# A change to a kernel

A Trainium2 kernel in Tile. Each change is traced through the code before it is run; then its result is given, and at the end why.

## The inputs

The reference program's inputs, by name, type and shape:

~~~text
L0_attn_a_x: float32 [8, 512, 128]
L0_attn_a_time_maa_x: float32 [128]
L0_attn_a_time_maa_w: float32 [128]
L0_attn_a_time_maa_k: float32 [128]
L0_attn_a_time_maa_v: float32 [128]
L0_attn_a_time_maa_r: float32 [128]
L0_attn_a_time_maa_g: float32 [128]
L0_attn_a_time_maa_w1: float32 [128, 160]
L0_attn_a_time_maa_w2: float32 [5, 32, 128]
L0_attn_a_time_decay: float32 [128]
L0_attn_a_time_decay_w1: float32 [128, 64]
L0_attn_a_time_decay_w2: float32 [64, 128]
L0_attn_a_time_faaaa: float32 [16, 8]
L0_attn_a_W_r: float32 [128, 128]
L0_attn_a_W_k: float32 [128, 128]
L0_attn_a_W_v: float32 [128, 128]
L0_attn_a_W_g: float32 [128, 128]
L0_attn_a_W_o: float32 [128, 128]
L0_attn_a_ln_gamma: float32 [128]
L0_attn_a_ln_beta: float32 [128]
L0_attn_b_Wq: float32 [128, 128]
L0_attn_b_Wk: float32 [128, 128]
L0_attn_b_Wv: float32 [128, 128]
L0_attn_b_Wo: float32 [128, 128]
L0_attn_b_Wqp: float32 [128, 128]
L0_attn_b_Wkp: float32 [128, 128]
L0_attn_b_lambda_raw: float32 [16]
L0_ffn_router_w: float32 [8, 128]
L0_ffn_w1: float32 [8, 256, 128]
L0_ffn_w2: float32 [8, 128, 256]
~~~

## The kernel

This version passes the check below.

~~~python
import math
from contextlib import ExitStack
import concourse.bass as bass
import concourse.tile as tile
from concourse import mybir
from concourse._compat import with_exitstack
FP = mybir.dt.float32
FR = mybir.dt.float32r
BF = mybir.dt.bfloat16
U32 = mybir.dt.uint32
AF = mybir.ActivationFunctionType
ALU = mybir.AluOpType
AX = mybir.AxisListType
PSUM = bass.MemoryType.PSUM
B, T, C = 8, 512, 128
H, K = 16, 8
NT = T // 128
E, F = 8, 256
LN_EPS = 1e-5
GN_EPS = 1e-5 * 8**2
AMP_EPS = 1e-6
SCALE = 1.0 / math.sqrt(K)
PI = 3.1415925
MASKED = -1e30
LOWEST = -3e38
ROUND = 2.0**23
TRIG, LOGS, GELU = "silu_and_others", "natural_log_exp_and_others", "gelu_and_others"
PAIR = 2
TILES = PAIR * T * 2 // 128 + E - 1
COLS = dict(ident=128, tie=64, mean=128, iota=TILES + 1, which=2, reset=E * PAIR * NT)
MIX_COLS = dict(sel=64, block=128, center=128, pmean=128)
BF_COLS = dict(mask=T, before=128, ones=128)
def columns(table):
    at, n = {}, 0
    for name, w in table.items():
        at[name] = slice(n, n + w)
        n += w
    return at, n
@with_exitstack
def hybrid_layer_kernel(
    ctx: ExitStack,
    tc: tile.TileContext,
    x: bass.AP,
    vecs: bass.AP,
    maa_w1: bass.AP,
    maa_w2: bass.AP,
    dec_w1: bass.AP,
    dec_w2: bass.AP,
    w_rkvgo: bass.AP,
    w_attn: bass.AP,
    w_ao: bass.AP,
    router: bass.AP,
    experts: bass.AP,
    consts: bass.AP,
    mix_consts: bass.AP,
    bf_consts: bass.AP,
    out: bass.AP,
    qk_dram: bass.AP,
    mv_dram: bass.AP,
    av_dram: bass.AP,
    xs0_dram: bass.AP,
    xs1_dram: bass.AP,
    ys0_dram: bass.AP,
    ys1_dram: bass.AP,
):
    nc = tc.nc
    xs_dram, ys_dram = (xs0_dram, xs1_dram), (ys0_dram, ys1_dram)
    V, G, A, PE, SP = nc.vector, nc.gpsimd, nc.scalar, nc.tensor, nc.sync
    cp = ctx.enter_context(tc.tile_pool(name="const", bufs=1))
    me = ctx.enter_context(tc.tile_pool(name="moe", bufs=1))
    at = ctx.enter_context(tc.tile_pool(name="feat", bufs=1))
    pe_ = ctx.enter_context(tc.tile_pool(name="pe", bufs=3, space=PSUM))
    def const(name, shape, src=None, dtype=FP, eng=None, pool=None):
        t = (pool or cp).tile(shape, dtype, tag=name, name=name)
        if src is not None:
            (eng or SP).dma_start(t, src)
        return t
    def bank(name, pool=None, tag="e"):
        return (pool or pe_).tile([128, T], FP, tag=tag, name=name)
    xb = [cp.tile([128, NT, C], FP, tag=f"x{b}", name=f"x{b}") for b in range(B)]
    def load_x(b):
        SP.dma_start(xb[b], x[b].rearrange("(t p) c -> p t c", p=128))
    load_x(0)
    cols, n_cols = columns(COLS)
    cst = const("cst", [128, n_cols], consts, eng=A)
    ident, head_mean = cst[:, cols["ident"]], cst[:, cols["mean"]]
    vec = const("vec", [128, 11], vecs, eng=A)
    maa_x, maa_f, decay, u = vec[:, 0:1], vec[:, 1:6], vec[:, 6:7], vec[:, 7:8]
    gamma, beta, lam_c = vec[:, 8:9], vec[:, 9:10], vec[:, 10:11]
    rwt = const("rwt", [128, E], router)
    wv = const("wv", [128, C], w_attn[:, 4 * C : 5 * C])
    wao = const("wao", [128, C], w_ao)
    bcols, n_bcols = columns(BF_COLS)
    in_bf = const("in_bf", [128, n_bcols], dtype=BF)
    def filled(name, shape, value):
        t = const(name, shape)
        G.memset(t, value)
        return t
    neg_half = filled("neg_half", [128, NT], -0.5)
    euler = filled("euler", [128, PAIR * NT], math.e)
    ones = filled("ones", [128, 1], 1.0)
    amp_eps = filled("amp_eps", [128, 1], AMP_EPS)
    gn_eps = filled("gn_eps", [128, 1], GN_EPS)
    wah = const("wah", [128, 4 * C], dtype=FR)
    wal = const("wal", [128, 4 * C], dtype=FR)
    with tc.tile_pool(name="parts", bufs=1) as pp:
        wa = const("wa", [128, 4 * C], w_attn[:, 0 : 4 * C], pool=pp)
        V.tensor_copy(wah, wa)
        V.tensor_tensor(wal, wa, wah.bitcast(FP), ALU.subtract)
        fb = const("fb", [128, n_bcols], bf_consts, pool=pp)
        V.tensor_copy(in_bf, fb)
        zero = const("zero", [128, C], pool=pp)
        G.memset(zero, 0.0)
        for i in range(2):
            SP.dma_start(
                xs_dram[i].rearrange("(j p) c -> p j c", p=128), zero.unsqueeze(1).to_broadcast([128, TILES, C])
            )
    visit = dict(table=None, load=None, acts=[])
    def follows(ins, before):
        tc.add_manual_dep(
            ins, before.name,
            mybir.DependencyInfo(mybir.DependencyClass.NoSync, mybir.DependencyReason.DATA),
            reason="activation tables",
        )
    def act(table, *args, **kw):
        if table != visit["table"]:
            load = A.preload_act_table_set(table).ins
            for ins in [visit["load"]] * (visit["load"] is not None) + visit["acts"]:
                follows(load, ins)
            visit.update(table=table, load=load, acts=[])
        ins = A.activation(*args, **kw).ins
        follows(ins, visit["load"])
        visit["acts"].append(ins)
    act(GELU, lam_c, lam_c, AF.Tanh)
    G.tensor_scalar(lam_c, lam_c, -0.25, None, ALU.mult)
    G.tensor_scalar(gamma, gamma, -0.25, None, ALU.mult)
    G.tensor_scalar(beta, beta, 0.5, None, ALU.mult)
    def normalized(b, pool, tag="xn", bufs=1):
        def tile_(name, shape, bufs=1):
            return pool.tile([128, NT, *shape], FP, tag=tag + name, name=tag + name, bufs=bufs)
        st, mv, rs, xn = tile_("st", [6]), tile_("mv", [2]), tile_("rs", []), tile_("", [C], bufs)
        for t in range(NT):
            V.bn_stats(st[:, t, :], xb[b][:, t, :])
        for t in range(NT):
            V.bn_aggr(mv[:, t, :], st[:, t, :])
        G.tensor_scalar(rs, mv[:, :, 1], LN_EPS, None, ALU.add)
        G.tensor_tensor(rs, rs, neg_half, ALU.pow)
        for t in range(NT):
            V.tensor_scalar(
                xn[:, t, :], xb[b][:, t, :], mv[:, t, 0:1], rs[:, t : t + 1], ALU.subtract, ALU.mult
            )
        return xn
    def transposed(xn, p):
        for t in range(NT):
            PE.transpose(p[:, t * 128 : (t + 1) * 128], xn[:, t, :], ident)
        return p
    def product(p, wh, wl, xh, xl):
        PE.matmul(p, wh, xh, start=True, stop=False)
        PE.matmul(p, wh, xl, start=False, stop=False)
        PE.matmul(p, wl, xh, start=False, stop=True)
    def run(*lists):
        n = max(map(len, lists), default=0)
        done = [0] * len(lists)
        for i in range(n):
            for k, steps in enumerate(lists):
                while done[k] * n < (i + 1) * len(steps):
                    steps[done[k]]()
                    done[k] += 1
    def last_of_pool():
        return next(
            i for i in reversed(nc.cur_bb.bb.instructions)
            if i.engine == mybir.EngineType.Pool and "Tensor" in type(i).__name__
        )
    group_of = [0]
    def moe(bs, last):
        turn = group_of[0] % 2
        group_of[0] += 1
        xs, ys = xs_dram[turn], ys_dram[turn]
        TT = NT * len(bs)
        n_tiles = TT * 2 + E - 1
        w = {"xn": []}
        def small(name, shape, dtype=FP, bufs=1):
            return me.tile([128, *shape], dtype, tag=f"{name}{len(shape)}", name=name, bufs=bufs)
        lg = small("lg", [PAIR * NT, E], bufs=2)[:, 0:TT]
        def norm(k):
            xn = normalized(bs[k], me, "xg", 2)
            w["xn"].append(xn)
            xnt = me.tile([128, T], FP, tag="xgt", name="xgt")
            A.copy(xnt, transposed(xn, bank("pt")))
            pl = bank("pl")
            for t in range(NT):
                PE.matmul(
                    pl[:, t * E : (t + 1) * E], xnt[:, t * 128 : (t + 1) * 128], rwt, start=True, stop=True
                )
            V.tensor_copy(lg[:, k * NT : (k + 1) * NT], pl[:, : NT * E].rearrange("p (t e) -> p t e", e=E))
        def rank():
            other = lg.unsqueeze(2).to_broadcast([128, TT, E, E])
            own = lg.unsqueeze(3).to_broadcast([128, TT, E, E])
            front = small("front", [PAIR * NT, E, E], BF)[:, 0:TT]
            level = small("level", [PAIR * NT, E, E], BF)[:, 0:TT]
            V.tensor_tensor(level, other, own, ALU.is_equal)
            V.tensor_tensor(front, other, own, ALU.is_gt)
            flat = level.rearrange("p t e f -> p t (e f)")
            G.tensor_tensor(flat, flat, cst[:, cols["tie"]].unsqueeze(1).to_broadcast([128, TT, E * E]), ALU.mult)
            G.tensor_tensor(front, front, level, ALU.add)
            ahead = small("ahead", [PAIR * NT, E])[:, 0:TT]
            V.tensor_reduce(ahead, front, AX.X, ALU.add)
            w["sel"] = sel = small("sel", [2, PAIR * NT, E])[:, :, 0:TT]
            V.tensor_tensor(
                sel, ahead.unsqueeze(1).to_broadcast([128, 2, TT, E]),
                cst[:, cols["which"]].unsqueeze(2).unsqueeze(3).to_broadcast([128, 2, TT, E]), ALU.is_equal,
            )
            w["m"] = m = small("m", [E, PAIR * NT], BF)[:, :, 0:TT]
            V.tensor_tensor(m.rearrange("p e t -> p t e"), sel[:, 0], sel[:, 1], ALU.add)
        def place():
            sel, m = w["sel"], w["m"]
            p = bank("pp")
            before, total = (
                p[:, i * E * TT : (i + 1) * E * TT].rearrange("p (e t) -> p e t", e=E) for i in range(2)
            )
            PE.matmul(before, in_bf[:, bcols["before"]], m, start=True, stop=True)
            PE.matmul(total, in_bf[:, bcols["ones"]], m, start=True, stop=True)
            sums = small("sums", [E, PAIR * NT])[:, :, 0:TT]
            reset = cst[:, cols["reset"]].rearrange("p (e t) -> p e t", e=E)[:, :, 0:TT]
            V.tensor_copy(sums, total)
            incl = small("incl", [E, PAIR * NT])[:, :, 0:TT]
            for e in range(E):
                V.tensor_tensor_scan(incl[:, e, :], reset[:, e, :], sums[:, e, :], 0.0, ALU.mult, ALU.add)
            ends = small("ends", [3, E])
            V.tensor_scalar(ends[:, 0], incl[:, :, TT - 1], 1.0 / 128, 63.5 / 128, ALU.mult, ALU.add)
            V.tensor_scalar(ends[:, 0], ends[:, 0], ROUND, ROUND, ALU.add, ALU.subtract)
            V.tensor_tensor_scan(
                ends[:, 1], ones.to_broadcast([128, E]), ends[:, 0], 0.0, ALU.mult, ALU.add
            )
            V.tensor_tensor(ends[:, 2], ends[:, 1], ends[:, 0], ALU.subtract)
            V.tensor_tensor(incl, incl, sums, ALU.subtract)
            V.scalar_tensor_tensor(
                incl, ends[:, 2].unsqueeze(2).to_broadcast([128, E, TT]), 128.0, incl, ALU.mult, ALU.add
            )
            V.tensor_tensor(incl, incl, before, ALU.add)
            own = small("own", [2, PAIR * NT, E])[:, :, 0:TT]
            slot = incl.rearrange("p e t -> p t e").unsqueeze(1).to_broadcast([128, 2, TT, E])
            V.tensor_tensor(own, sel, slot, ALU.mult)
            at_ = small("at", [2, PAIR * NT])[:, :, 0:TT]
            V.tensor_reduce(at_, own, AX.X, ALU.add)
            w["slot"] = slots = small("slots", [2, PAIR * NT], U32, bufs=2)[:, :, 0:TT]
            V.tensor_copy(slots, at_)
            of = small("of", [TILES, E])[0:1, 0:n_tiles]
            V.tensor_tensor(
                of, ends[0:1, 1].unsqueeze(1).to_broadcast([1, n_tiles, E]),
                cst[0:1, cols["iota"]][:, 0:n_tiles].unsqueeze(2).to_broadcast([1, n_tiles, E]), ALU.is_le,
            )
            tile_of = small("tile_of", [TILES])[0:1, 0:n_tiles]
            V.tensor_reduce(tile_of, of, AX.X, ALU.add)
            w["expert"] = expert = small("expert", [TILES], U32, bufs=2)[0:1, 0:n_tiles]
            V.tensor_scalar(expert, tile_of, E - 1.0, None, ALU.min)
        def weigh():
            sel = w["sel"]
            own = small("own", [2, PAIR * NT, E])[:, :, 0:TT]
            V.tensor_tensor(own, sel, lg.unsqueeze(1).to_broadcast([128, 2, TT, E]), ALU.mult)
            w["gate"] = g = small("gate", [2, PAIR * NT], bufs=2)[:, :, 0:TT]
            V.tensor_reduce(g, own, AX.X, ALU.add)
            d = small("d", [PAIR * NT])[:, 0:TT]
            V.tensor_tensor(d, g[:, 1], g[:, 0], ALU.subtract)
            G.tensor_tensor(d, euler[:, 0:TT], d, ALU.pow)
            V.tensor_scalar(g[:, 0], d, 1.0, None, ALU.add)
            V.reciprocal(g[:, 0], g[:, 0])
            V.tensor_tensor(g[:, 1], d, g[:, 0], ALU.mult)
        def scatter(k, t, i):
            q = k * NT + t
            with tc.issue_after(last_of_pool()):
                ins = G.indirect_dma_start(
                    xs, bass.IndirectOffsetOnAxis(ap=w["slot"][:, i, q : q + 1], axis=0), w["xn"][k][:, t, :], None,
                    bounds_check=n_tiles * 128 - 1,
                ).ins
            key = f"slots of {bs[0]} {last}"
            tc.declare_no_dep(ins, group=key, reason="other slots")
            tc.add_to_no_dep_group(key, ins)
        def fetch(p):
            js = range(2 * p, min(2 * p + 2, n_tiles))
            if p % 2 == 0:
                n = min(4, n_tiles - 2 * p)
                xt = me.tile([128, 4, C], FP, tag="xs", name="xs", bufs=2)
                SP.dma_start(xt[:, 0:n], xs[256 * p : 256 * p + 128 * n].rearrange("(j p) c -> p j c", p=128))
                w["xt", p // 2] = xt, n
            w["wt", p] = []
            for j in js:
                e = SP.value_load(w["expert"][0:1, j : j + 1], min_val=0, max_val=E - 1)
                wt_ = me.tile([128, 2 * F], FP, tag="wt", name="wt", bufs=6)
                SP.dma_start(wt_, experts[bass.ds(e * 128, 128), :])
                w["wt", p].append(wt_)
        def up(p):
            if p % 2 == 0:
                xt, n = w["xt", p // 2]
                px = bank("px")
                for j in range(n):
                    PE.transpose(px[:, j * 128 : (j + 1) * 128], xt[:, j, :], ident)
                w["xT"] = me.tile([128, 4 * C], FP, tag="xT", name="xT", bufs=2)
                A.copy(w["xT"][:, 0 : n * 128], px[:, 0 : n * 128])
            ws = w["wt", p]
            ph = bank("ph")
            for j in range(len(ws)):
                s = (2 * (p % 2) + j) * 128
                for i in range(2):
                    r = (2 * j + i) * 128
                    PE.matmul(
                        ph[:, r : r + 128], ws[j][:, i * 128 : (i + 1) * 128], w["xT"][:, s : s + 128],
                        start=True, stop=True,
                    )
            w["h", p] = h = me.tile([128, T], FP, tag="h", name="h", bufs=3)
            act(GELU, h[:, 0 : len(ws) * 256], ph[:, 0 : len(ws) * 256], AF.Gelu)
        def down(p):
            h, ws = w.pop(("h", p)), w.pop(("wt", p))
            if p % 2 == 0:
                w["py"] = bank("py")
            py = w["py"]
            for j in range(len(ws)):
                s = (2 * (p % 2) + j) * 128
                for i in range(2):
                    r = (2 * j + i) * 128
                    PE.matmul(
                        py[:, s : s + 128], h[:, r : r + 128], ws[j][:, F + i * 128 : F + (i + 1) * 128],
                        start=(i == 0), stop=(i == 1),
                    )
            if p % 2 or p == n_pairs - 1:
                c = p // 2
                n = min(4, n_tiles - 4 * c)
                yb = me.tile([128, 4, C], FP, tag="yb", name="yb", bufs=2)
                A.copy(yb[:, 0:n].rearrange("p j c -> p (j c)"), py[:, 0 : n * 128])
                SP.dma_start(ys[4 * c * 128 : (4 * c + n) * 128].rearrange("(j p) c -> p j c", p=128), yb[:, 0:n])
        def collect(k, t, i):
            b, q = bs[k], k * NT + t
            yg = me.tile([128, C], FP, tag="yg", name="yg", bufs=6)
            with tc.issue_after(last_of_pool()):
                G.indirect_dma_start(
                    yg, None, ys, bass.IndirectOffsetOnAxis(ap=w["slot"][:, i, q : q + 1], axis=0),
                    bounds_check=n_tiles * 128 - 1,
                )
            V.scalar_tensor_tensor(
                xb[b][:, t, :], yg, w["gate"][:, i, q : q + 1], xb[b][:, t, :], ALU.mult, ALU.add
            )
            if last and t == NT - 1 and i == 1:
                SP.dma_start(out[b].rearrange("(t p) c -> p t c", p=128), xb[b])
        n_pairs = -(-n_tiles // 2)
        ks = range(len(bs))
        sort = [lambda k=k: norm(k) for k in ks] + [rank, place, weigh]
        each = [(k, t, i) for k in ks for t in range(NT) for i in range(2)]
        scatters = [lambda a=a: scatter(*a) for a in each]
        def tiles(lo, hi):
            lo, hi = (min(3 * i, n_pairs) for i in (lo, hi))
            def step(p):
                if p == lo:
                    fetch(p)
                if p < hi:
                    up(p)
                if p > lo:
                    down(p - 1)
                if p + 1 < hi:
                    fetch(p + 1)
            return [lambda p=p: step(p) for p in range(lo, hi + 1)]
        return sort, scatters, tiles, [lambda a=a: collect(*a) for a in each]
    class Group:
        def __init__(self, bs, last):
            self.sort, self.scatters, self.tiles, self.collects = moe(bs, last)
    def features(b):
        w = {}
        def norm():
            xn = normalized(b, at)
            p = transposed(xn, bank("pt"))
            w["xnt"] = xnt = at.tile([128, T], FP, tag="xnt", name="xnt")
            A.copy(xnt, p)
            w["xh"] = at.tile([128, T], FR, tag="xh", name="xh")
            A.copy(w["xh"], p)
            w["xl"] = at.tile([128, T], FR, tag="xl", name="xl")
            V.tensor_tensor(w["xl"], xnt, w["xh"].bitcast(FP), ALU.subtract)
        def projected(i):
            p = bank("pj")
            s = slice(i * C, (i + 1) * C)
            product(p, wah[:, s], wal[:, s], w["xh"], w["xl"])
            return p
        def wide(tag):
            return at.tile([128, 2, T], FP, tag=tag, name=tag)
        def part(f, full, times=1.0):
            hi = at.tile([128, 2, T], FR, tag="hi", name="hi")
            G.tensor_scalar(hi, full, times, 1.0, ALU.mult, ALU.mult)
            lo = at.tile([128, 2, T], FR, tag="lo", name="lo")
            V.scalar_tensor_tensor(lo, full, times, hi.bitcast(FP), ALU.mult, ALU.subtract)
            for i, src in enumerate((hi, lo)):
                r = 24 * i + 8 * f
                for side in range(2):
                    SP.dma_start(
                        qk_dram[b, side, r : r + 8].rearrange("d h t -> h d t"), src[:, side, :].bitcast(FP)
                    )
        def raws():
            w["raw"], w["y"] = wide("t1"), wide("t2")
            for i in range(2):
                p = projected(i)
                A.copy(w["raw"][:, i, :], p)
                A.activation(w["y"][:, i, :], p, AF.Abs)
            part(0, w["raw"])
        def values():
            p = bank("pv")
            for t in range(NT):
                s = slice(t * 128, (t + 1) * 128)
                PE.matmul(p[:, s], w["xnt"][:, s], wv, start=True, stop=True)
            v = at.tile([128, T], FP, tag="v", name="v")
            A.copy(v, p)
            SP.dma_start(av_dram[b], v.rearrange("p (t c) -> p t c", c=C))
        def softplus():
            raw, y = w["raw"], w["y"]
            act(LOGS, y, y, AF.Exp, scale=-1.0)
            w["amp"], w["d"] = amp, d = wide("t3"), wide("t4")
            act(LOGS, amp, y, AF.Ln, bias=ones)
            V.tensor_scalar(d, y, 1.0, 1.0, ALU.add, ALU.subtract)
            G.tensor_tensor(d, y, d, ALU.subtract)
            V.scalar_tensor_tensor(d, raw, 0.0, d, ALU.max, ALU.add)
            V.tensor_tensor(amp, amp, d, ALU.add)
            A.activation(y, amp, AF.Square)
            w["p"] = []
            for i in range(2):
                p = bank("pq")
                PE.matmul(p, head_mean, y[:, i, :], start=True, stop=True)
                w["p"].append(p)
        def normed():
            y, amp, d = w["y"], w["amp"], w["d"]
            for i in range(2):
                act(LOGS, y[:, i, :], w["p"][i], AF.Ln, bias=amp_eps)
            act(LOGS, y, y, AF.Exp, scale=-0.5)
            A.activation(d, y, AF.Square)
            for i in range(2):
                V.scalar_tensor_tensor(d[:, i, :], w["p"][i], AMP_EPS, d[:, i, :], ALU.add, ALU.mult)
            V.scalar_tensor_tensor(y, d, 3.0, y, ALU.subtract, ALU.mult)
            for i, c in enumerate((lam_c, neg_half[:, 0:1])):
                V.scalar_tensor_tensor(amp[:, i, :], amp[:, i, :], c, y[:, i, :], ALU.mult, ALU.mult)
        def phases():
            th, sn, amp = wide("t1"), wide("t4"), w["amp"]
            for i in range(2):
                act(TRIG, th[:, i, :], projected(2 + i), AF.Tanh)
            act(TRIG, sn, th, AF.Sin, scale=PI)
            act(TRIG, th, th, AF.Sin, scale=PI / 2)
            V.tensor_tensor(sn, sn, amp, ALU.mult)
            part(2, sn)
            A.activation(th, th, AF.Square)
            V.scalar_tensor_tensor(th, th, 0.5, amp, ALU.subtract, ALU.mult)
            part(1, th, -2.0)
        return [norm, raws, values], [softplus, normed], [phases]
    firsts = [Group((2 * g, 2 * g + 1), False) for g in range(B // 2)]
    seconds = [Group(bs, True) for bs in ((0, 1), (2, 3), (4, 5), (6,), (7,))]
    none = ([], [], [])
    taken = [
        (firsts[0], 3, {4: (0, 2), 5: (2, 4)}, 6),
        (firsts[1], 5, {6: (0, 2), 7: (2, 4)}, 8),
        (firsts[2], 7, {8: (0, 2), 9: (2, 4)}, 10),
        (firsts[3], 9, {11: (0, 2), 13: (2, 4)}, 14),
        (seconds[0], 13, {15: (0, 2), 17: (2, 4)}, 18),
        (seconds[1], 17, {19: (0, 2), 21: (2, 4)}, 22),
        (seconds[2], 21, {23: (0, 4)}, 24),
        (seconds[3], 23, {}, None),
    ]
    def beside(turn):
        collects, sort, scatters, tiles_ = [], [], [], []
        for group, sorted_, of, collected in taken:
            if turn == collected:
                collects += group.collects
            if turn == sorted_:
                sort += group.sort
            if turn == sorted_ + 1:
                scatters += group.scatters
            if turn in of:
                tiles_ += group.tiles(*of[turn])
        return collects, sort, scatters, tiles_
    with (
        tc.tile_pool(name="rwc", bufs=1) as rc,
        tc.tile_pool(name="rw1", bufs=1) as rw,
        tc.tile_pool(name="rw2", bufs=2) as rw2,
        tc.tile_pool(name="pmm", bufs=4, space=PSUM) as mm,
        tc.tile_pool(name="pyt", bufs=1, space=PSUM) as py,
    ):
        mcols, n_mcols = columns(MIX_COLS)
        mst = const("mst", [128, n_mcols], mix_consts, eng=A, pool=rc)
        sel_j = mst[:, mcols["sel"]].rearrange("p (a m) -> p a m", a=2)
        block, center, pmean = (mst[:, mcols[n]] for n in ("block", "center", "pmean"))
        mw1 = const("mw1", [128, 160], maa_w1, eng=A, pool=rc)
        mw2a = const("mw2a", [128, C], maa_w2[0:128, :], eng=A, pool=rc)
        mw2b = const("mw2b", [32, C], maa_w2[128:160, :], eng=A, pool=rc)
        dw1 = const("dw1", [128, 64], dec_w1, eng=A, pool=rc)
        dw2 = const("dw2", [64, C], dec_w2, eng=A, pool=rc)
        wt = const("wt", [128, 5, C], w_rkvgo, eng=A, pool=rc)
        w_r, w_k, w_v, w_g, w_o = (wt[:, i, :] for i in range(5))
        for b in range(1, B):
            load_x(b)
        kept = {}
        def mix_inputs(b):
            w = {}
            def mbank(name):
                return bank(name, mm, "mm")
            def norm():
                xn = normalized(b, rw)
                xnt = rw2.tile([128, T + 1], FP, tag="xnt", name="xnt")
                G.memset(xnt[:, 0:1], 0.0)
                A.copy(xnt[:, 1 : T + 1], transposed(xn, mbank("pt")))
                w["xn"] = xnt[:, 1 : T + 1]
                w["xx"] = xx = rw.tile([128, T], FP, tag="xx", name="xx")
                G.tensor_tensor(xx, xnt[:, 0:T], w["xn"], ALU.subtract)
                w["xm"] = rw.tile([128, T], FP, tag="xm", name="xm")
                V.scalar_tensor_tensor(w["xm"], xx, maa_x, w["xn"], ALU.mult, ALU.add)
            def tanhs():
                pa = mbank("pa")
                PE.matmul(pa, mw1[:, 0:128], w["xm"], start=True, stop=True)
                w["ma"] = rw.tile([128, T], FP, tag="ma", name="ma")
                act(GELU, w["ma"], pa, AF.Tanh)
                pb = mbank("pb")
                PE.matmul(pb[0:32, :], mw1[:, 128:160], w["xm"], start=True, stop=True)
                w["mb"] = rw.tile([32, T], FP, tag="mb", name="mb")
                act(GELU, w["mb"], pb[0:32, :], AF.Tanh)
            def mixed(f):
                pf = mbank("pf")
                if f < 4:
                    s = slice(32 * f, 32 * f + 32)
                    PE.matmul(pf, mw2a[s, :], w["ma"][s, :], start=True, stop=True)
                else:
                    PE.matmul(pf, mw2b, w["mb"], start=True, stop=True)
                xf = rw.tile([128, T], FP, tag="xf", name="xf", bufs=3)
                V.scalar_tensor_tensor(xf, pf, maa_f[:, f : f + 1], w["xx"], ALU.add, ALU.mult)
                G.tensor_tensor(xf, xf, w["xn"], ALU.add)
                w[f] = xf
            def projected(f, weight):
                p = mbank("p")
                PE.matmul(p, weight, w[f], start=True, stop=True)
                return p
            def decays():
                pd = mbank("pd")
                PE.matmul(pd[0:64, :], dw1, w[0], start=True, stop=True)
                w["td"] = rw.tile([64, T], FP, tag="td", name="td")
                act(GELU, w["td"], pd[0:64, :], AF.Tanh)
            def kept_as(name, f, weight):
                p = projected(f, weight)
                w[name] = rw2.tile([128, T], FP, tag=name, name=name)
                A.copy(w[name], p)
            def values():
                kept_as("vt", 2, w_v)
                for m in range(4):
                    SP.dma_start(mv_dram[b, :, :, m].rearrange("h a t -> a h t"), w["vt"][32 * m : 32 * m + 32])
                w["vr"] = []
                src = mv_dram[b].rearrange("h a m t -> h (a m t)")
                for jp in range(K // 2):
                    vr = rw.tile([128, 2, T], FP, tag="vr", name="vr", bufs=5)
                    SP.dma_start(
                        vr.rearrange("p j t -> p (j t)"),
                        src[:, 2 * jp * T : (2 * jp + 2) * T].unsqueeze(1).to_broadcast([H, K, 2 * T]),
                    )
                    w["vr"].append(vr)
            def bonus():
                w["ruk"] = rw2.tile([128, T], FP, tag="ruk", name="ruk")
                V.scalar_tensor_tensor(w["ruk"], w["rt"], u, w["kt"], ALU.mult, ALU.mult)
            def gate():
                p = projected(4, w_g)
                w["g"] = rw2.tile([128, T], FP, tag="g", name="g")
                act(GELU, w["g"], p, AF.Tanh, scale=0.5)
                V.scalar_tensor_tensor(w["g"], w["g"], 1.0, p, ALU.add, ALU.mult)
            def exps():
                pw = mbank("pw")
                PE.matmul(pw, dw2, w["td"], start=True, stop=True)
                wd = rw2.tile([128, T], FP, tag="wd", name="wd")
                act(LOGS, wd, pw, AF.Exp, bias=decay)
                act(LOGS, wd, wd, AF.Exp, scale=-1.0)
                w["wd"] = wd
                kept[b] = w
            return [
                norm,
                tanhs,
                lambda: (mixed(0), mixed(2)),
                lambda: (decays(), mixed(1)),
                lambda: (values(), mixed(3)),
                lambda: (kept_as("kt", 1, w_k), mixed(4)),
                lambda: (kept_as("rt", 3, w_r), bonus(), gate()),
            ], [exps]
        def recur(b):
            w = kept[b]
            kvs = []
            def states(jp):
                if jp == 0:
                    w["yt"] = bank("yt", py, "yt")
                yt = w["yt"]
                kv = rw.tile([128, 2, T], FP, tag="kv", name="kv", bufs=3)
                V.tensor_tensor(kv, w["vr"][jp], w["kt"].unsqueeze(1).to_broadcast([128, 2, T]), ALU.mult)
                S = rw.tile([128, 2, T + 1], FP, tag="S", name="S", bufs=2)
                G.memset(S[:, :, 0:1], 0.0)
                for j in range(2):
                    V.tensor_tensor_scan(S[:, j, 1 : T + 1], w["wd"], kv[:, j, :], 0.0, ALU.mult, ALU.add)
                G.tensor_tensor(kv, S[:, :, 0:T], w["rt"].unsqueeze(1).to_broadcast([128, 2, T]), ALU.mult)
                kvs.append(kv)
                if jp % 2:
                    for m in range(4):
                        PE.matmul(
                            yt[32 * m : 32 * m + 32, :], sel_j[:, jp // 2, :], kvs[-2 + m // 2][:, m % 2, :],
                            start=(jp == 1), stop=(jp == 3),
                        )
            def centered():
                p = bank("pb", mm, "mm")
                PE.matmul(p, block, w["ruk"], start=True, stop=True)
                y = rw.tile([128, T], FP, tag="yn", name="y")
                V.tensor_tensor(y, p, w["vt"], ALU.mult)
                V.tensor_tensor(y, w["yt"], y, ALU.add)
                w["yc"] = yc = bank("yc", py, "yt")
                PE.matmul(yc, center, y, start=True, stop=True)
                sq = rw.tile([128, T], FP, tag="sq", name="sq")
                A.activation(sq, yc, AF.Square)
                w["p"] = bank("pv", mm, "mm")
                PE.matmul(w["p"], pmean, sq, start=True, stop=True)
            def normed():
                ri = rw.tile([128, T], FP, tag="sq", name="ri")
                act(LOGS, ri, w["p"], AF.Ln, bias=gn_eps)
                act(LOGS, ri, ri, AF.Exp, scale=-0.5)
                yn = rw.tile([128, T], FP, tag="yn", name="yn")
                A.activation(yn, ri, AF.Square)
                V.scalar_tensor_tensor(yn, w["p"], GN_EPS, yn, ALU.add, ALU.mult)
                V.scalar_tensor_tensor(ri, yn, 3.0, ri, ALU.subtract, ALU.mult)
                V.scalar_tensor_tensor(yn, w["yc"], gamma, ri, ALU.mult, ALU.mult)
                V.scalar_tensor_tensor(yn, yn, beta, w["g"], ALU.add, ALU.mult)
                po = bank("po", mm, "mm")
                for t in range(NT):
                    s = slice(t * 128, (t + 1) * 128)
                    PE.matmul(po[:, s], yn[:, s], w_o, start=True, stop=True)
                V.tensor_tensor(xb[b], po.rearrange("p (t c) -> p t c", c=C), xb[b], ALU.add)
            return [lambda jp=jp: states(jp) for jp in range(K // 2)] + [centered], [normed]
        for i in range(B + 1):
            r1 = mix_inputs(i) if i < B else ([], [])
            r2 = recur(i - 1) if 0 <= i - 1 < B else ([], [])
            p = features(i - 7) if 0 <= i - 7 < B else none
            collects, sort, scatters, tiles_ = beside(i)
            run(r1[0], collects + scatters + sort, r2[0], p[0])
            run(tiles_)
            run(r1[1] + p[1], r2[1])
            run(p[2])
    with (
        tc.tile_pool(name="atc", bufs=1) as ac,
        tc.tile_pool(name="at2", bufs=2) as at2,
        tc.tile_pool(name="ate", bufs=4) as ae,
        tc.tile_pool(name="ats", bufs=4, space=PSUM) as ps,
        tc.tile_pool(name="ato", bufs=1, space=PSUM) as po_,
    ):
        NB = 4
        qs = [ac.tile([128, 4, T], FR, tag=f"qs{i}", name=f"qs{i}") for i in range(NB)]
        ks = [ac.tile([128, 4, T], FR, tag=f"ks{i}", name=f"ks{i}") for i in range(NB)]
        for i in range(NB):
            V.tensor_copy(ks[i][96:98].rearrange("p h t -> p (h t)"), ones[96:98].to_broadcast([2, 4 * T]))
        va = ac.tile([128, NT, H, 32], FP, tag="va", name="va")
        G.memset(va, 0.0)
        G.memset(va[:, :, :, 8:9], 1.0)
        mask_of_query = in_bf[:, bcols["mask"]]
        def load_v(b):
            v = at2.tile([128, NT, C], FP, tag="v", name="v", bufs=1)
            SP.dma_start(v, av_dram[b])
            A.copy(va[:, :, :, 0:8].rearrange("p t h d -> p (t h) d"), v.rearrange("p t (h d) -> p (t h) d", d=K))
        def load(n):
            b, g = divmod(n, 4)
            hs = slice(4 * g, 4 * g + 4)
            q, k = qs[n % NB], ks[n % NB]
            for dst, side, src in (
                (q[0:48], 0, slice(0, 48)), (k[0:48], 1, slice(0, 48)), (k[48:96], 1, slice(0, 48)),
                (q[48:72], 0, slice(24, 48)), (q[72:96], 0, slice(0, 24)),
            ):
                SP.dma_start(dst.bitcast(FP), qk_dram[b, side, src, hs, :])
        def maxima(n):
            q, k = qs[n % NB], ks[n % NB]
            top = at2.tile([128, 4, NT], FP, tag="top", name="top", bufs=2)
            def block(h, ibs):
                sc = bank("sa", ps, "sc")
                for ib in ibs:
                    at0 = 256 if ib == 1 else 0
                    w = max(256, (ib + 1) * 128)
                    PE.matmul(
                        sc[:, at0 : at0 + w], q[0:96, h, ib * 128 : (ib + 1) * 128], k[0:96, h, 0:w],
                        start=True, stop=True,
                    )
                for ib in ibs:
                    at0 = 256 if ib == 1 else 0
                    w = (ib + 1) * 128
                    masked = at2.tile([128, T], BF, tag="masked", name="masked")
                    V.tensor_tensor_reduce(
                        masked[:, 0:w], sc[:, at0 : at0 + w], mask_of_query[:, T - w : T], 1.0, LOWEST,
                        ALU.add, ALU.max, top[:, h, ib : ib + 1],
                    )
            def end():
                p = bank("pm")
                PE.transpose(p[0:16, 0:128], top.rearrange("p h i -> p (h i)"), ident)
                m = at2.tile([16, 2, 128], FR, tag="m", name="m")
                A.mul(m[:, 0, :], p[0:16, 0:128], -1.0)
                V.scalar_tensor_tensor(
                    m[:, 1, :], p[0:16, 0:128], -1.0, m[:, 0, :].bitcast(FP), ALU.mult, ALU.subtract
                )
                for i in range(2):
                    SP.dma_start(
                        q[96 + i : 97 + i].rearrange("p h (i t) -> p (h i) t", i=NT).bitcast(FP),
                        m[:, i, :].bitcast(FP),
                    )
            return [(lambda h=h, ibs=ibs: block(h, ibs)) for h in range(4) for ibs in ((0, 1), (2,), (3,))], end
        ao_of = {}
        def attend(n):
            b, g = divmod(n, 4)
            q, k = qs[n % NB], ks[n % NB]
            po = bank("po", po_, "po")
            exs = {}
            def block(jb, hp):
                i0 = jb * 128
                n = T - i0
                ex = ae.tile([128, 2, T], FP, tag="ex", name="ex")
                d = 0 if n >= 256 else 128
                for a in range(2):
                    h = 2 * hp + a
                    sc = bank("sb", ps, "sc")
                    PE.matmul(
                        sc[:, 0 : n + d], k[0:98, h, i0 : i0 + 128], q[0:98, h, T - n - d : T], start=True, stop=True
                    )
                    act(LOGS, ex[:, a, 0:n], sc[:, d : d + n], AF.Exp, scale=SCALE)
                G.affine_select(
                    ex[:, :, 0:128], ex[:, :, 0:128], pattern=[[0, 2], [1, 128]], compare_op=ALU.is_ge, fill=0.0,
                    base=0, channel_multiplier=-1,
                )
                exs[jb, hp] = ex
            def mix(jb):
                i0 = jb * 128
                for h in range(4):
                    PE.matmul(
                        po[32 * h : 32 * h + 32, i0:T], va[:, jb, 4 * g + h, :], exs[jb, h // 2][:, h % 2, 0 : T - i0],
                        start=(jb == 0), stop=(jb == NT - 1),
                    )
            def end():
                os_ = at2.tile([128, T], FP, tag="os", name="os")
                A.copy(os_, po)
                pt = bank("pto")
                for t in range(NT):
                    PE.transpose(pt[:, t * 128 : (t + 1) * 128], os_[:, t * 128 : (t + 1) * 128], ident)
                pq = pt.rearrange("p (t h d) -> p (t h) d", t=NT, h=4)
                rec = at2.tile([128, NT * 4], FP, tag="rec", name="rec")
                V.reciprocal(rec, pq[:, :, 8])
                if g == 0:
                    ao_of[b] = at2.tile([128, NT, 4, 4 * K], FP, tag="ao", name="ao", bufs=1)
                ao = ao_of[b]
                V.tensor_tensor(
                    ao[:, :, g, :].rearrange("p t (h d) -> p t h d", d=K),
                    pt.rearrange("p (t h d) -> p t h d", t=NT, h=4)[:, :, :, 0:K],
                    rec.rearrange("p (t h) -> p t h", h=4).unsqueeze(3).to_broadcast([128, NT, 4, K]),
                    ALU.mult,
                )
                if g < 3:
                    return
                pa = bank("pa")
                for t in range(NT):
                    PE.transpose(
                        pa[:, t * 128 : (t + 1) * 128], ao[:, t, :, :].rearrange("p g d -> p (g d)"), ident
                    )
                aot = at2.tile([128, T], FP, tag="os", name="aot")
                A.copy(aot, pa)
                pw = bank("pw")
                for t in range(NT):
                    s = slice(t * 128, (t + 1) * 128)
                    PE.matmul(pw[:, s], aot[:, s], wao, start=True, stop=True)
                V.tensor_tensor(xb[b], pw.rearrange("p (t c) -> p t c", c=C), xb[b], ALU.add)
            return block, mix, end
        UNITS = 4 * B
        def tops(*units):
            steps = []
            for n in units:
                if n < UNITS:
                    blocks, end = maxima(n)
                    steps += blocks + [end]
            return steps
        load_v(0)
        for n in range(4):
            load(n)
        run(tops(0, 1))
        for i in range(B):
            p = features(i + 2) if i + 2 < B else none
            u = 4 * i
            for g in range(4):
                n = u + g
                half = g // 2
                if g % 2 == 0:
                    collects, sort, scatters, tiles_ = beside(B + 1 + 2 * i + half)
                    dmas = collects + scatters
                    m = len(dmas) // 2
                    beside_ = (
                        (dmas[:m], sort + (p[0] if half == 0 else [])), (dmas[m:], p[1] if half == 0 else [])
                    )
                if g == 0:
                    run(tiles_, tops(n + 2, n + 3))
                    if i > 0:
                        run(trig)
                    trig = p[2]
                    if i > 0:
                        load_v(i)
                block, mix, end = attend(n)
                steps = []
                for j in range(8):
                    jb, hp = divmod(j, 2)
                    steps.append(lambda jb=jb, hp=hp: block(jb, hp))
                    if j % 2 == 0 and j > 0:
                        steps.append(lambda jb=jb: mix(jb - 1))
                steps.append(lambda: mix(NT - 1))
                run(steps, tops(n + 3) if g in (1, 2) else [], *beside_[g % 2])
                end()
                if n + 4 < UNITS:
                    load(n + 4)
        for group in (seconds[3], seconds[4]):
            run(group.sort if group is seconds[4] else [])
            run(group.scatters if group is seconds[4] else [])
            run(group.tiles(0, 4))
            run(group.collects)
def _constants(np):
    def filled(table):
        at, n = columns(table)
        return at, np.zeros((128, n), np.float32)
    head = np.arange(128) // K
    same = (head[:, None] == head[None, :]).astype(np.float32)
    e, t, at = np.arange(E), np.arange(PAIR * NT), np.arange(128)
    cols, c = filled(COLS)
    c[:, cols["ident"]] = np.eye(128)
    c[:, cols["tie"]] = (e[None, :] < e[:, None]).astype(np.float32).reshape(1, 64)
    c[:, cols["mean"]] = same / K
    c[:, cols["iota"]] = np.arange(TILES + 1)
    c[:, cols["which"]] = np.arange(2)
    c[:, cols["reset"]] = np.broadcast_to(t > 0, (E, PAIR * NT)).reshape(1, -1)
    order = _order(np)
    phead = head[order]
    psame = (phead[:, None] == phead[None, :]).astype(np.float32)
    mcols, m = filled(MIX_COLS)
    sel = np.zeros((128, 2, 32), np.float32)
    for a in range(2):
        sel[at, a, 16 * a + head] = 1.0
    m[:, mcols["sel"]] = sel.reshape(128, 64)
    m[:, mcols["block"]] = head[:, None] == phead[None, :]
    m[:, mcols["center"]] = np.eye(128) - psame / K
    m[:, mcols["pmean"]] = psame / K
    bcols, f = filled(BF_COLS)
    mask = np.zeros((128, T), np.float32)
    mask[:, T - 128 :] = np.where(at[None, :] <= at[:, None], 0.0, MASKED)
    f[:, bcols["mask"]] = mask
    f[:, bcols["before"]] = at[:, None] < at[None, :]
    f[:, bcols["ones"]] = 1.0
    return c, m, f
def _order(np):
    order = np.zeros(C, np.int64)
    for h in range(H):
        for j in range(K):
            order[32 * (j % 4) + 16 * (j // 4) + h] = h * K + j
    return order
def kernel(**inputs):
    import numpy as np
    import concourse.bacc as bacc
    from concourse.bass_utils import run_bass_kernel_spmd
    a = {n: np.asarray(v) for n, v in inputs.items()}
    p, q = "L0_attn_a_", "L0_attn_b_"
    order = _order(np)
    consts, mix_consts, bf_consts = _constants(np)
    w1 = a["L0_ffn_w1"].transpose(0, 2, 1)
    w2 = a["L0_ffn_w2"].reshape(E, C, 2, 128).transpose(0, 3, 2, 1).reshape(E, 128, 2 * C)
    laid = {
        "x": a[p + "x"],
        "vecs": np.stack(
            [a[p + "time_maa_" + n] for n in "xwkvrg"]
            + [a[p + "time_decay"], a[p + "time_faaaa"].reshape(C), a[p + "ln_gamma"][order], a[p + "ln_beta"][order]]
            + [np.repeat(a[q + "lambda_raw"], K)],
            axis=1,
        ),
        "maa_w1": a[p + "time_maa_w1"],
        "maa_w2": a[p + "time_maa_w2"].reshape(160, C),
        "dec_w1": a[p + "time_decay_w1"],
        "dec_w2": a[p + "time_decay_w2"],
        "w_rkvgo": np.stack(
            [a[p + "W_r"], a[p + "W_k"], a[p + "W_v"][:, order], a[p + "W_g"][:, order], a[p + "W_o"][order]], axis=1
        ),
        "w_attn": np.concatenate([a[q + n] for n in ("Wq", "Wk", "Wqp", "Wkp", "Wv")], axis=1),
        "w_ao": a[q + "Wo"],
        "router": a["L0_ffn_router_w"].T,
        "experts": np.concatenate([w1, w2], axis=2).reshape(E * 128, 2 * F),
        "consts": consts,
        "mix_consts": mix_consts,
        "bf_consts": bf_consts,
    }
    nc = bacc.Bacc("TRN2", target_bir_lowering=False, num_devices=1)
    arrays, args = {}, []
    for name, v in laid.items():
        v = np.ascontiguousarray(v)
        arrays[f"in_{name}_dram"] = v
        args.append(
            nc.dram_tensor(f"in_{name}_dram", v.shape, mybir.dt.from_np(v.dtype), kind="ExternalInput").ap()
        )
    args.append(nc.dram_tensor("out_dram", (B, T, C), FP, kind="ExternalOutput").ap())
    for name, shape in (
        ("qk_dram", (B, 2, 6 * K, H, T)),
        ("mv_dram", (B, H, 2, 4, T)),
        ("av_dram", (B, 128, NT, C)),
        ("xs0_dram", (TILES * 128, C)),
        ("xs1_dram", (TILES * 128, C)),
        ("ys0_dram", (TILES * 128, C)),
        ("ys1_dram", (TILES * 128, C)),
    ):
        args.append(nc.dram_tensor(name, shape, FP, kind="Internal").ap())
    with tile.TileContext(nc, schedule_with_timeline_sim=True) as tc:
        hybrid_layer_kernel(tc, *args)
    r = run_bass_kernel_spmd(nc, [arrays], core_ids=[0])
    return r.results[0]["out_dram"]
~~~

## The check

Each version is built for the chip and then run in the instruction-level simulator with its race detector on. The run must end, and the outputs must be finite and agree with the reference within bounds. A version can fail by a data race, a semaphore race, a deadlock, NaN or inf, wrong values, a read of memory that it has not written, or a refusal by the build. The simulator fills memory that was never written with NaN and refuses most reads of bytes that still belong to an earlier tile. Tile gives a tile its slot at its first write; tiles of one tag take their slots in the order in which the code first writes them, while other ready work may be reordered; a deadlock over slots is found when the kernel is built.

## Change 1, to the kernel above

~~~diff
--- before.py
+++ after.py
@@ -243,7 +243,7 @@
             V.tensor_tensor(own, sel, slot, ALU.mult)
             at_ = small("at", [2, PAIR * NT])[:, :, 0:TT]
             V.tensor_reduce(at_, own, AX.X, ALU.add)
-            w["slot"] = slots = small("slots", [2, PAIR * NT], U32, bufs=2)[:, :, 0:TT]
+            w["slot"] = slots = small("slots", [2, PAIR * NT], U32, bufs=3)[:, :, 0:TT]
             V.tensor_copy(slots, at_)
             of = small("of", [TILES, E])[0:1, 0:n_tiles]
             V.tensor_tensor(
@@ -252,13 +252,13 @@
             )
             tile_of = small("tile_of", [TILES])[0:1, 0:n_tiles]
             V.tensor_reduce(tile_of, of, AX.X, ALU.add)
-            w["expert"] = expert = small("expert", [TILES], U32, bufs=2)[0:1, 0:n_tiles]
+            w["expert"] = expert = small("expert", [TILES], U32, bufs=3)[0:1, 0:n_tiles]
             V.tensor_scalar(expert, tile_of, E - 1.0, None, ALU.min)
         def weigh():
             sel = w["sel"]
             own = small("own", [2, PAIR * NT, E])[:, :, 0:TT]
             V.tensor_tensor(own, sel, lg.unsqueeze(1).to_broadcast([128, 2, TT, E]), ALU.mult)
-            w["gate"] = g = small("gate", [2, PAIR * NT], bufs=2)[:, :, 0:TT]
+            w["gate"] = g = small("gate", [2, PAIR * NT], bufs=3)[:, :, 0:TT]
             V.tensor_reduce(g, own, AX.X, ALU.add)
             d = small("d", [PAIR * NT])[:, 0:TT]
             V.tensor_tensor(d, g[:, 1], g[:, 0], ALU.subtract)
@@ -448,27 +448,29 @@
     seconds = [Group(bs, True) for bs in ((0, 1), (2, 3), (4, 5), (6,), (7,))]
     none = ([], [], [])
     taken = [
-        (firsts[0], 3, {4: (0, 2), 5: (2, 4)}, 6),
-        (firsts[1], 5, {6: (0, 2), 7: (2, 4)}, 8),
-        (firsts[2], 7, {8: (0, 2), 9: (2, 4)}, 10),
-        (firsts[3], 9, {11: (0, 2), 13: (2, 4)}, 14),
-        (seconds[0], 13, {15: (0, 2), 17: (2, 4)}, 18),
-        (seconds[1], 17, {19: (0, 2), 21: (2, 4)}, 22),
-        (seconds[2], 21, {23: (0, 4)}, 24),
-        (seconds[3], 23, {}, None),
+        (firsts[0], 3, {3: (0, 4), 4: (4, 16)}, {4: (0, 2), 5: (2, 4)}, {6: (0, 8), 7: (8, 16)}),
+        (firsts[1], 5, {5: (0, 4), 6: (4, 16)}, {6: (0, 2), 7: (2, 4)}, {8: (0, 16)}),
+        (firsts[2], 7, {7: (0, 4), 8: (4, 16)}, {8: (0, 2), 9: (2, 4)}, {9: (0, 8), 10: (8, 16)}),
+        (firsts[3], 9, {9: (0, 4), 10: (4, 16)}, {11: (0, 2), 13: (2, 4)}, {14: (0, 8), 15: (8, 16)}),
+        (seconds[0], 13, {13: (0, 6), 14: (6, 16)}, {15: (0, 2), 17: (2, 4)}, {17: (0, 4), 18: (4, 10), 19: (10, 16)}),
+        (seconds[1], 17, {17: (0, 6), 18: (6, 16)}, {19: (0, 2), 21: (2, 4)}, {21: (0, 4), 22: (4, 10), 23: (10, 16)}),
+        (seconds[2], 21, {21: (0, 6), 22: (6, 16)}, {23: (0, 4)}, {23: (0, 6), 24: (6, 16)}),
+        (seconds[3], 23, {24: (0, 8)}, {}, {}),
     ]
     def beside(turn):
-        collects, sort, scatters, tiles_ = [], [], [], []
-        for group, sorted_, of, collected in taken:
-            if turn == collected:
-                collects += group.collects
+        sort, scatters, tiles_, collects = [], [], [], []
+        for group, sorted_, scattered, tiled, collected in taken:
+            if turn in collected:
+                lo, hi = collected[turn]
+                collects += group.collects[lo:hi]
             if turn == sorted_:
                 sort += group.sort
-            if turn == sorted_ + 1:
-                scatters += group.scatters
-            if turn in of:
-                tiles_ += group.tiles(*of[turn])
-        return collects, sort, scatters, tiles_
+            if turn in scattered:
+                lo, hi = scattered[turn]
+                scatters += group.scatters[lo:hi]
+            if turn in tiled:
+                tiles_ += group.tiles(*tiled[turn])
+        return sort, scatters, tiles_, collects
     with (
         tc.tile_pool(name="rwc", bufs=1) as rc,
         tc.tile_pool(name="rw1", bufs=1) as rw,
@@ -628,8 +630,8 @@
             r1 = mix_inputs(i) if i < B else ([], [])
             r2 = recur(i - 1) if 0 <= i - 1 < B else ([], [])
             p = features(i - 7) if 0 <= i - 7 < B else none
-            collects, sort, scatters, tiles_ = beside(i)
-            run(r1[0], collects + scatters + sort, r2[0], p[0])
+            sort, scatters, tiles_, collects = beside(i)
+            run(r1[0], sort + scatters if sort else scatters, collects, r2[0], p[0])
             run(tiles_)
             run(r1[1] + p[1], r2[1])
             run(p[2])
@@ -778,11 +780,12 @@
                 n = u + g
                 half = g // 2
                 if g % 2 == 0:
-                    collects, sort, scatters, tiles_ = beside(B + 1 + 2 * i + half)
-                    dmas = collects + scatters
-                    m = len(dmas) // 2
+                    sort, scatters, tiles_, collects = beside(B + 1 + 2 * i + half)
+                    m = 0 if sort else len(scatters) // 2
+                    c = len(collects) if sort else len(collects) // 2
                     beside_ = (
-                        (dmas[:m], sort + (p[0] if half == 0 else [])), (dmas[m:], p[1] if half == 0 else [])
+                        (collects[:c], scatters[:m], sort + (p[0] if half == 0 else [])),
+                        (collects[c:], scatters[m:], p[1] if half == 0 else []),
                     )
                 if g == 0:
                     run(tiles_, tops(n + 2, n + 3))
~~~

### Trace

1. The diff, in order.
- `slots`, `expert`, `gate`: `bufs` goes from 2 to 3 (tags `slots2`, `expert1`, `gate2` in `me`).
- `taken`: explicit slices for scatters and collects per turn; sort and tile turns are unchanged.
- `beside`: new five-field unpack, slices, and return order `sort, scatters, tiles_, collects`.
- First loop: sort and scatters share one list, collects get their own.
- Attention loop: new split points `m` and `c`; three lists at each even g, three at each odd g.

2. Do names and slices fit? Both callers unpack in the returned order. `each` has 2·4·2 = 16 entries for a pair and 8 for a single batch. Scatter slices: (0,4)+(4,16), (0,6)+(6,16), and `seconds[3]` (0,8). Collect slices: 0-8-16, 0-16, 0-4-10-16, 0-6-16. Each index occurs exactly once, so no row goes missing. The tail loop handles the collects of `seconds[3]` and everything of `seconds[4]`.

3. Can a scatter be traced before its `w["slot"]` and `w["xn"]` exist? At turn 3, `sort + scatters if sort else scatters` parses as `(sort + scatters) if sort else scatters`. The list is norm, norm, rank, place, weigh, then scatters 0..3, and `run` keeps the order within a list. Turns 5 and 7 are alike. At turn 9, in the attention loop, `m = 0 if sort` gives `scatters[:0]` at g=0 beside sort and all four at g=1. Turns 13, 17 and 21 have the same shape with six. No turn mixes one group's sort with another group's scatters.

4. Do all scatters precede their tiles? `firsts[0]` scatters at turns 3 and 4, and `run(tiles_)` follows the mixed run of turn 4. `firsts[1]` has 5,6 against tiles 6; `firsts[2]` has 7,8 against 8; `firsts[3]` 9,10 against 11. The seconds: 13,14 against 15; 17,18 against 19; 21,22 against 23; 24 against the tail. Attention tiles run only under `if g == 0`, i.e. at turn 9+2i; the tiled turns 9, 11, 13, 15, 17, 19, 21, 23 are all odd, so none is dropped.

5. Could a collect be traced before its last tile, reading `ys` too early? Several now share a turn: turn 9 (`firsts[2]` tiles (2,4), collects 0..7), turns 17, 21 and 23. At g=0 `run(tiles_, tops(...))` stands before the `run(steps, ..., *beside_[g % 2])` that holds collects. At turn 8 the first loop runs collects before tiles, but those are `firsts[1]` collects, whose tiles ended at turn 7, beside `firsts[2]` tiles.

6. Is a DRAM buffer overwritten while another group still needs it? `turn` alternates over nine groups.
- `ys0`: tiles 4,5, collects 6,7; tiles 8,9, collects 9,10; tiles 15,17, collects 17–19; tiles 23, collects 23,24; then `seconds[4]`.
- `ys1`: tiles 6,7, collects 8; tiles 11,13, collects 14,15; tiles 19,21, collects 21–23; then the `seconds[3]` tail.
- `xs0`: scatters 7,8 after the fetches of 4,5; 13,14 after 8,9; 21,22 after 15,17.
- `xs1`: 9,10 after 6,7; 17,18 after 11,13; 24 after 19,21.
Users come in sequence, and the tile framework tracks these accesses. The exemption covers only one key, `f"slots of {bs[0]} {last}"`, which is distinct for all nine groups; its members go to distinct slots computed by `place`.

7. The three-deep tags: does a fourth tile wait on something traced later? A `slots` tile lives from sort to last collect: 3–7, 5–8, 7–10, 9–15, 13–19, 17–23, 21–24, 23–tail, tail. The tile of group n needs group n−3 done: 9 after 7, 13 after 8, 17 after 10, 21 after 15, 23 after 19, tail after 23. With two slots turn 7 would have been tight, since `firsts[2]` sorts beside the `firsts[0]` collects; three slots remove that. `gate` has nearly the same life. `expert` is last read by `fetch`, earlier still.

8. `xg` keeps `bufs=2` and each slot is held until the last scatter of its batch. Is the next norm ever before it? Scatters end at 4, 6, 8, 10, 14, 18, 22, 24; the next norms are at 5, 7, 9, 13, 17, 21, 23, tail. Each norm comes later. `lg` (two slots) and `sel` end in `weigh`, inside sort.

9. Does `xb` hold the right value at each reader? `firsts[0]` now collects batch 0 (k=0, indices 0..7) at turn 6 and batch 1 at turn 7. `features(0)` is at i=7, `features(1)` at i=8. `firsts[1]` completes at 8; `features(2)` runs at turn 9. Batch 4 is collected at 9 and batch 5 at 10, while `features(4)`, `features(5)` come at 13 and 15. Batch 6 at 14 and 7 at 15 precede features at 17 and 19. Attention on batch b adds to `xb[b]` in turns 9+2b and 10+2b, after its first MoE collects: batch 7 adds at turn 24.

10. Second sorts: batches 0,1 finish attention by 12 (sort 13); 2,3 by 16 (17); 4,5 by 20 (21); 6 by 22 (23); 7 by 24 (tail). The output DMA fires on indices 7 and 15 of a group (t=3, i=1). For `seconds[0]`, index 7 is in slice (4,10) at turn 18, after 0..6; index 15 at turn 19. Slicing never puts it ahead of an earlier collect of its batch.

11. Could `issue_after(last_of_pool())` close a cycle? The edge goes to an instruction already traced. Slot waits also point back, by steps 7 and 8, and the table edges in `follows` point to earlier activations. `yg` has six slots, each written and consumed inside one `collect`. The earliest unscheduled instruction can always go.

12. PSUM: scatters and collects take no bank. `sort` uses `pt`, `pl`, `pp` within single steps. The two `pq` banks held from `softplus` to `normed` stay at g=1 while sort stays at g=0, so tag `e` with three banks keeps its order. `pm` at g=1 makes the third and is read in its own step.

13. Space in the attention phase, bytes per partition, 32-byte rounding: const 24960; `me` 46272 with the three enlarged tags; `feat` 34976; `atc` 73728; `at2` 12544; `ate` 16384. The total is 208864. The Trainium skill's SBUF page gives 224 − 16, about 208 KiB, leaving about 4,000 bytes. The change itself adds 64+96+64 = 224. The RWKV phase totals about 205440, also below.

14. Weighing: no read, slot or buffer was found out of order. The riskiest new accesses are the collects in the turn of their group's last tiles (9, 17, 21, 23), closed by `run(tiles_, tops(n + 2, n + 3))` preceding the beside lists; next is the turn-7 overlap, closed by `bufs=3`. The version is expected to build and give the same values; the residual risk is in scheduler behaviour not visible in the lines.

Verdict before the run: it passes the check (chance of passing: 88 in 100).

### Result

The version passed the check.

## Why change 1 passed

A near version deadlocked:

~~~text
DeadlockException: Deadlock detected!
Tile slots_2564 (needed by I-2565, InstTensorCopy from kernel.py::247) is waiting for a slot of tag 'slots2' of pool 'moe' (bufs=2); all of that tag's slots are held by slots_1520, slots_781.
Tile gate_2608 (needed by I-2609, InstTensorReduce from kernel.py::262) is waiting for a slot of tag 'gate2' of pool 'moe' (bufs=2); all of that tag's slots are held by gate_1537, gate_798.
Tile wt_3367 (needed by I-3368, InstDMACopy from kernel.py::290) is waiting for a slot of tag 'wt' (without tag= or offset=, a tile's tag is its name) of pool 'moe' (bufs=6); all of that tag's slots are held by wt_3251, wt_3262, wt_3288, wt_3299, wt_3324, wt_3335.
[cut]
~~~

From that version to this one:

~~~diff
--- before.py
+++ after.py
@@ -244,5 +244,5 @@
             at_ = small("at", [2, PAIR * NT])[:, :, 0:TT]
             V.tensor_reduce(at_, own, AX.X, ALU.add)
-            w["slot"] = slots = small("slots", [2, PAIR * NT], U32, bufs=2)[:, :, 0:TT]
+            w["slot"] = slots = small("slots", [2, PAIR * NT], U32, bufs=3)[:, :, 0:TT]
             V.tensor_copy(slots, at_)
             of = small("of", [TILES, E])[0:1, 0:n_tiles]
@@ -253,5 +253,5 @@
             tile_of = small("tile_of", [TILES])[0:1, 0:n_tiles]
             V.tensor_reduce(tile_of, of, AX.X, ALU.add)
-            w["expert"] = expert = small("expert", [TILES], U32, bufs=2)[0:1, 0:n_tiles]
+            w["expert"] = expert = small("expert", [TILES], U32, bufs=3)[0:1, 0:n_tiles]
             V.tensor_scalar(expert, tile_of, E - 1.0, None, ALU.min)
         def weigh():
@@ -259,5 +259,5 @@
             own = small("own", [2, PAIR * NT, E])[:, :, 0:TT]
             V.tensor_tensor(own, sel, lg.unsqueeze(1).to_broadcast([128, 2, TT, E]), ALU.mult)
-            w["gate"] = g = small("gate", [2, PAIR * NT], bufs=2)[:, :, 0:TT]
+            w["gate"] = g = small("gate", [2, PAIR * NT], bufs=3)[:, :, 0:TT]
             V.tensor_reduce(g, own, AX.X, ALU.add)
             d = small("d", [PAIR * NT])[:, 0:TT]
~~~

At turn 7 `firsts[2]` sorts while `firsts[0]` still runs collects 8 to 15 and `firsts[1]` waits for turn 8. Three groups then hold live `slots` and `gate` tiles, and `bufs=3` gives each its own.

The near version has `bufs=2` there. Its message names `slots_2564` waiting on `slots_1520` and `slots_781`, and `gate_2608` on `gate_1537` and `gate_798`: the third group against the first two.

By hand, `run` has nine trips. `place` comes after three of the eight collects and `weigh` after four, so readers of the first group's tiles are traced later. The collect right after `weigh` takes, through `issue_after(last_of_pool())`, an edge to the `pow` in `weigh`; that waits for the new `gate`, which waits for that collect. This cycle is likely; the message names only the slot waits, and the `wt` wait is likely downstream.

The rule, from the message and the code: a new tile needs a free slot of its tag, and where none is free, the release that it waits for may not hang on an instruction queued behind that tile's users. In the earlier kernel collects of `firsts[0]` ended at turn 6, before the sort at 7, so two slots sufficed. The deadlock arises in the build, so nothing reaches a chip.

The trace in hindsight. The forecast was right. Step 7 decided it: lives 3–7, 5–8 and 7–10 overlap at turn 7, and "three slots remove that". Recounted, its later pairs (9 after 7 up to tail after 23) hold.

Step 9 is false in "adds to `xb[b]` in turns 9+2b and 10+2b": `if g < 3: return` leaves only turn 10+2b. Its conclusion survives, since batch 7 still adds at turn 24.

The sum in step 13 recomputes to 208864 bytes, about 4,000 below about 212,800, and 205440 for the earlier phase. Step 11 is sound only because of the slot lives in step 7. The pass settles the doubt left about the scheduler for this build and simulator run.

To carry over. When collects are spread into a turn where a later group sorts, count the groups whose `slots` and `gate` tiles are live at once against `bufs`, and check whether a releasing reader is queued behind the new tile's users through `issue_after`.
